# A change to a kernel

A Trainium2 kernel in Tile. Each change is traced through the code before it is run; then its result is given, and at the end why.

## The kernel

This version passes the check below. Parts that the changes do not touch are left out, as marked.

~~~python
import itertools
import math
from contextlib import ExitStack
import numpy as np
import concourse.bass as bass
import concourse.tile as tile
from concourse import mybir
from concourse._compat import with_exitstack
from concourse.masks import make_identity
F32 = mybir.dt.float32
AF = mybir.ActivationFunctionType
ALU = mybir.AluOpType
AX = mybir.AxisListType
PSUM = bass.MemoryType.PSUM
P = 128
D = 256
T = 1024
NT = T // P
# ... lines 19 to 21 left out
NH, HD, DR = 16, 16, 32
NPAIR = NH // 2
KD = HD + DR
VW = HD + 1
SCALE = 1.0 / math.sqrt(HD + DR)
QS = -SCALE
LOW, HIGH = 1e-30, 1e10
TURN = 1e17
DEPTH, HEADS, DH, WINDOW = 2, 8, 64, 128
INNER = HEADS * DH
HID = int(D * 4 * 2 / 3)
HCH = [(i, min(P, HID - i)) for i in range(0, HID, P)]
NHC = len(HCH)
CH = 512
NCH = T // CH
class Evacuate:
    def __init__(self, nc, pattern):
        self.nc, self.pattern, self.n = nc, pattern, 0
    def __call__(self, out, in_):
# ... lines 41 to 44 left out
        else:
            self.nc.scalar.copy(out, in_)
# ... lines 47 to 74 left out
):
    nc = tc.nc
    B = x.shape[0]
    const = ctx.enter_context(tc.tile_pool(name="const", bufs=1))
    dram = ctx.enter_context(tc.tile_pool(name="dram", bufs=1, space=bass.MemoryType.DRAM))
    ident = const.tile([P, P], F32, name="ident")
    make_identity(nc, ident)
    half = const.tile([P, 16], F32, name="half")
    nc.gpsimd.memset(half, -0.5)
    x2d = [dram.tile([P, NT, D], F32, tag=f"x2d{b}", name=f"x2d{b}") for b in range(B)]
# ... lines 85 to 88 left out
    def norm_some(xt, n, dst, off, wide, tag, small, psum, evac, b):
# ... lines 90 to 92 left out
            nc.vector.bn_stats(st, xt[:, t, :])
            nc.vector.bn_aggr(mv[:, t, :], st)
        ve = small.tile([P, n], F32, tag="ve", name=f"ve{b}")
        nc.vector.tensor_scalar(ve, mv[:, :, 1], EPS, None, ALU.add)
        rstd = small.tile([P, n], F32, tag="rstd", name=f"rstd{b}")
        rsqrt(rstd, ve, n)
        for g in range(n // 4):
            xn = wide.tile([P, 4, D], F32, tag=tag, name=f"xn{b}_{g}")
            for i in range(4):
                t = 4 * g + i
                nc.vector.tensor_scalar(
                    xn[:, i, :], xt[:, t, :], mv[:, t, 0:1], rstd[:, t : t + 1], ALU.subtract, ALU.mult
                )
            for c in range(2):
                ps = psum.tile([P, 512], F32, tag="mm", name=f"psn{b}_{g}_{c}")
                for i in range(4):
                    nc.tensor.transpose(ps[:, i * P : (i + 1) * P], xn[:, i, c * P : (c + 1) * P], ident)
                evac(dst[:, c, off + g * 512 : off + (g + 1) * 512], ps)
    def mla(ctx: ExitStack, verdict):
        wp = ctx.enter_context(tc.tile_pool(name="w_mla", bufs=1))
        p1 = ctx.enter_context(tc.tile_pool(name="p1", bufs=1))
        even = ctx.enter_context(tc.tile_pool(name="even", bufs=1))
        xp = ctx.enter_context(tc.tile_pool(name="x_mla", bufs=3))
        odd = ctx.enter_context(tc.tile_pool(name="odd", bufs=1))
        late = ctx.enter_context(tc.tile_pool(name="late", bufs=1))
        small = ctx.enter_context(tc.tile_pool(name="small1", bufs=2))
        pscore = ctx.enter_context(tc.tile_pool(name="pscore", bufs=2, space=PSUM))
        pacc = ctx.enter_context(tc.tile_pool(name="pacc", bufs=1, space=PSUM))
        psum = ctx.enter_context(tc.tile_pool(name="psum1", bufs=2, space=PSUM))
        of = (even, odd)
        on_v, on_a = Evacuate(nc, "v"), Evacuate(nc, "a")
        HALF = [slice(n * 512, (n + 1) * 512) for n in range(2)]
        def load_x(b):
            xt = xp.tile([P, NT, D], F32, tag="x", name=f"x{b}")
            for g in range(2):
                nc.sync.dma_start(
                    xt[:, 4 * g : 4 * g + 4, :],
# ... lines 130 to 135 stand in the diff
        wqrope = wp.tile([P, 2, DR], F32, name="wqrope")
        wkrope = wp.tile([P, DR], F32, name="wkrope")
        nc.scalar.dma_start(wqrope, W_q_rope.rearrange("(c p) d -> p c d", p=P))
        nc.scalar.dma_start(wkrope, W_k_rope)
        tab = wp.tile([P, 2, T], F32, name="tab")
        nc.scalar.dma_start(tab, rope_tab)
        wqnat = wp.tile([P, 2, D], F32, name="wqnat")
        nc.sync.dma_start(wqnat, W_q.rearrange("(c p) d -> p c d", p=P))
        wknat = wp.tile([P, D], F32, name="wknat")
        nc.sync.dma_start(wknat, W_k_up)
        wv = wp.tile([P, D], F32, name="wv")
        nc.sync.dma_start(wv, W_v_up)
        wout = late.tile([P, 2, D], F32, name="wout")
        nc.sync.dma_start(wout, W_o.rearrange("(c p) d -> p c d", p=P))
        wqr = wp.tile([P, 2, P], F32, name="wqr")
        wkr = wp.tile([P, 1, P], F32, name="wkr")
        HR = DR // 2
        for dst, src, plain in ((wqr, wqrope, (1, 1, 0, 0)), (wkr, wkrope.unsqueeze(1), (1, 0, 1, 0))):
            for n, same in enumerate(plain):
                for a in range(2):
# ... lines 156 to 172 stand in the diff
            nc.gpsimd.memset(t[:, :, : NH * VW].rearrange("p t (h d) -> p t h d", d=VW)[..., HD:], 1.0)
            nc.gpsimd.memset(t[:, :, NH * VW :], 1.0)
            vs.append(t)
        ers = [late.tile([P, 1280 + 2048 * c], F32, name=f"er{c}") for c in range(2)]
        most = wp.tile([P, B * 12], F32, name="most")
        least = wp.tile([P, B * 12], F32, name="least")
# ... lines 179 to 184 stand in the diff
                b = self.b
                if part == 0:
                    if n == 0:
                        self.found = []
                    self.mv = small.tile([P, 4, 2], F32, tag="mv", name=f"mv{b}_{n}")
                mv = self.mv
                st = small.tile([P, 2, 6], F32, tag="bnst", name=f"bnst{b}_{n}_{part}")
                for i in range(2):
                    nc.vector.bn_stats(st[:, i], self.x[:, 4 * n + 2 * part + i, :])
                for i in range(2):
                    nc.vector.bn_aggr(mv[:, 2 * part + i, :], st[:, i])
                if part == 0:
                    return
                ve = small.tile([P, 4], F32, tag="ve", name=f"ve{b}_{n}")
                nc.vector.tensor_scalar(ve, mv[:, :, 1], EPS, None, ALU.add)
                rstd = small.tile([P, 4], F32, tag="rstd", name=f"rstd{b}_{n}")
                rsqrt(rstd, ve, 4)
                self.found.append((mv, rstd))
            def normalise(self, n, part):
                mv, rstd = self.found[n]
                if part == 0:
                    if n == 0:
                        self.xn = []
                    self.xn.append(p1.tile([P, 4, D], F32, tag="xn", name=f"xn{self.b}_{n}", bufs=3))
                xn = self.xn[n]
                for i in (2 * part, 2 * part + 1):
                    nc.vector.tensor_scalar(
                        xn[:, i, :], self.x[:, 4 * n + i, :], mv[:, i, 0:1], rstd[:, i : i + 1],
                        ALU.subtract, ALU.mult,
                    )
            def turn(self, n):
                if n == 0:
                    self.xnT = p1.tile([P, 2, T], F32, tag="xnT", name=f"xnT{self.b}")
# ... lines 218 to 269 stand in the diff
                )
# ... lines 271 to 284 stand in the diff
                if q0 == kb * P:
                    nc.gpsimd.affine_select(
                        out=er[:, :P], in_=er[:, :P], pattern=[[1, P]],
                        compare_op=ALU.is_ge, fill=0.0, base=0, channel_multiplier=-1,
                    )
            def start(self):
                b = self.b
# ... lines 292 to 338 stand in the diff
                    self.onat[:, 4 * c : 4 * c + 4, 4 * g : 4 * g + 4, :], ps[:, :, :, :HD],
# ... lines 340 to 400 stand in the diff
        line, done = [], []
        with tc.manual_schedule(engines={E.PE, E.DVE, E.Activation, E.Pool}):
            for b in range(B + 1):
                for step in range(len(units) if b < B else 9):
# ... lines 405 to 425 stand in the diff
        nc.vector.tensor_scalar(ok[:, 1, :], least, 1 / TURN, None, ALU.is_ge)
        verdict.add(ok.rearrange("p m n -> p (m n)"), "turn")
    ST = CH // P
    NF = HID // P
    FULL = NF * P
    REST = HID - FULL
    def local(ctx: ExitStack, verdict):
        wa = ctx.enter_context(tc.tile_pool(name="w_att", bufs=1))
        small = ctx.enter_context(tc.tile_pool(name="small3", bufs=4))
        px = ctx.enter_context(tc.tile_pool(name="l_x", bufs=3))
        pxT = ctx.enter_context(tc.tile_pool(name="l_xT", bufs=2))
        p1 = ctx.enter_context(tc.tile_pool(name="l1", bufs=1))
        p2 = ctx.enter_context(tc.tile_pool(name="l2", bufs=2))
        ppair = [ctx.enter_context(tc.tile_pool(name="pair0", bufs=1, space=PSUM))]
        psum = ctx.enter_context(tc.tile_pool(name="psum3", bufs=3, space=PSUM))
        ppair.append(ctx.enter_context(tc.tile_pool(name="pair1", bufs=1, space=PSUM)))
        pacc = ctx.enter_context(tc.tile_pool(name="pacc3", bufs=1, space=PSUM))
        evac = Evacuate(nc, "a")
        ones = p1.tile([P, 32], F32, name="ones_l")
        nc.gpsimd.memset(ones, 1.0)
        rest_hid = p1.tile([P, CH], F32, name="rest_hid")
        nc.gpsimd.memset(rest_hid, 0.0)
        nc.gpsimd.memset(rest_hid[32:64], 1.0)
        stats = p1.tile([P, 2, B * DEPTH * NT], F32, name="stats")
        xs = [dram.tile([P, NT, D], F32, tag=f"xs{b}", name=f"xs{b}") for b in range(B)]
        ys = [dram.tile([T + 1, D], F32, tag=f"y{i}", name=f"y{i}") for i in range(3)]
        zero = p1.tile([1, P], F32, name="zero")
        nc.gpsimd.memset(zero, 0.0)
        for y in ys:
            nc.sync.dma_start(y[0:1, P:], zero)
        H = DH // 2
        def load_attention(l):
            w = {}
            w["qkv"] = wa.tile([P, 2, 3 * INNER], F32, tag="qkv", name=f"l_qkv{l}")
            nc.sync.dma_start(w["qkv"], wqkv[l].rearrange("(c p) e -> p c e", p=P))
            for name, src in (("cos", xpos_cos), ("sin", xpos_sin)):
# ... lines 462 to 464 left out
                for i, sc_ in enumerate((q_scale, k_scale)):
# ... lines 466 to 470 left out
                nc.vector.tensor_tensor(
                    w[name], w[name], f.unsqueeze(1).to_broadcast([P, NT, 2, DH]), ALU.mult
                )
            return w
        def load_o(l):
            w = wa.tile([P, 4, D], F32, tag="o", name=f"l_o{l}")
# ... lines 477 to 484 left out
        def load_mlp(l):
# ... lines 486 to 488 left out
            w["2"] = wa.tile([P, NF + 1, D], F32, tag="2", name=f"l_2{l}")
# ... lines 490 to 508 left out
            with nc.allow_non_contiguous_dma(reason="columns of biases, once"):
# ... lines 510 to 521 left out
        def load_x2(b, n):
            xt = p1.tile([P, ST, D], F32, tag="x2", name=f"x2_{b}_{n}")
            nc.sync.dma_start(xt, x2d[b][:, ST * n : ST * n + ST])
            return xt
        def statistics(t, key):
# ... lines 527 to 532 left out
            nc.vector.tensor_scalar(ve, mv[:, :, 1], EPS, None, ALU.add)
# ... lines 534 to 536 left out
        def normalise(t, found):
            mv, rstd = found
            for i in range(ST):
                nc.vector.tensor_scalar(
                    t[:, i, :], t[:, i, :], mv[:, i, 0:1], rstd[:, i : i + 1], ALU.subtract, ALU.mult
                )
        def turn(dst, off, t, key, w=None):
            for c in range(2):
                ps = psum.tile([P, CH], F32, tag="mm", name=f"pst{key}_{c}")
                for i in range(ST):
                    nc.tensor.transpose(ps[:, i * P : (i + 1) * P], t[:, i, c * P : (c + 1) * P], ident)
                if w is None:
                    evac(dst[:, c, off : off + CH], ps)
                else:
                    nc.scalar.activation(
                        dst[:, c, off : off + CH], ps, AF.Identity, scale=w["gain"][:, c : c + 1],
                        bias=w["shift"][:, c : c + 1],
                    )
        def stream(b, l):
            xs_ = px.tile([P, NT, D], F32, tag="xs", name=f"xs{b}_{l}")
            parts = [slice(ST * n, ST * n + ST) for n in range(NCH)]
            for part in parts:
                nc.sync.dma_start(xs_[:, part], (xs if l else x2d)[b][:, part])
            yield
            if l == 0:
                found = [statistics(xs_[:, part], f"s{b}_{n}") for n, part in enumerate(parts)]
            yield
            if l == 0:
                for part, f in zip(parts, found):
                    normalise(xs_[:, part], f)
            yield
            xT = pxT.tile([P, 2, T + 1], F32, tag="xT", name=f"xT{b}_{l}")
            nc.gpsimd.memset(xT[:, 1, 0:1], 0.0)
            for n in range(NCH):
                turn(xT, 1 + n * CH, xs_[:, parts[n]], f"s{b}_{l}_{n}")
                yield xs_, xT
        qT = p1.tile([P, 4, T], F32, name="qT")
        pairs = [pool.tile([P, 4, 2 * P], F32, name=f"pair{i}") for i, pool in enumerate(ppair)]
# ... lines 575 to 577 left out
        class Pass:
            def __init__(self, n, l, b, w, x_, xT):
                self.n, self.l, self.b, self.w, self.x_, self.xT = n, l, b, w, x_, xT
                self.y = ys[n % 3]
                self.hs, self.rot, self.vs, self.kTs, self.pts, self.oTs = {}, {}, {}, {}, {}, {}
# ... lines 583 to 586 left out
            def qk(self, i):
# ... lines 588 to 599 left out
                nc.vector.tensor_tensor(t1, qk, A[:, i].unsqueeze(2).to_broadcast([P, 2, HEADS, DH]), ALU.mult)
                t2 = p1.tile([P, 2, HEADS, DH], F32, tag="t2", name=f"t2{key}")
                for lo, hi in ((0, H), (H, 0)):
                    nc.vector.tensor_tensor(
                        t2[:, :, :, lo : lo + H], qk[:, :, :, hi : hi + H],
                        S[:, i, :, lo : lo + H].unsqueeze(2).to_broadcast([P, 2, HEADS, H]), ALU.mult,
                    )
                ss = small.tile([P, 2, HEADS], F32, tag="ss", name=f"ss{key}")
                nc.vector.tensor_reduce(ss, sq, AX.X, ALU.add)
# ... lines 609 to 611 left out
                nc.gpsimd.tensor_tensor(t1, t1, t2, ALU.add)
                nc.gpsimd.tensor_tensor(t1, t1, rn.unsqueeze(3).to_broadcast([P, 2, HEADS, DH]), ALU.mult)
                self.rot[i] = t1
            def v(self, i):
                key = self.key(i)
                pv = psum.tile([P, INNER], F32, tag="mm", name=f"pv{key}")
# ... lines 618 to 623 left out
            def transposes(self, i):
                key = self.key(i)
                self.kTs[i] = p1.tile([P, 4, P], F32, tag="kT", name=f"kT{key}", bufs=2)
                r = self.rot.pop(i)
                for n, dst in ((0, qT[:, :, i * P : (i + 1) * P]), (1, self.kTs[i])):
                    ps = psum.tile([P, 4, P], F32, tag="mm", name=f"psq{key}_{n}")
                    flat = r[:, n].rearrange("p h d -> p (h d)")
                    for c in range(4):
                        nc.tensor.transpose(ps[:, c, :], flat[:, c * P : (c + 1) * P], ident)
                    evac(dst, ps)
            def scores(self, i):
                n = 2 if i + 1 < NT else 1
                kT = self.kTs.pop(i)
                self.pts[i] = []
                for g in range(2):
                    key = f"{self.key(i)}_{g}"
                    flat = next(turns)
                    for c in range(2):
                        for j in range(2):
                            rows = slice(64 * j, 64 * j + DH)
                            for t in range(4):
                                keys = slice(32 * t, 32 * t + 32)
                                q0, q1 = 32 * t, min(32 * t + 32 + P, n * P)
                                nc.tensor.matmul(
                                    flat[keys, 2 * j + c, q0:q1], kT[rows, 2 * g + c, keys],
                                    qT[rows, 2 * g + c, i * P + q0 : i * P + q1], start=True, stop=True,
                                )
                    pt = p1.tile([P, 4, 2 * P], F32, tag="pt", name=f"pt{key}", bufs=5)
                    nc.scalar.activation(pt[:, :, : n * P], flat[:, :, : n * P], AF.Exp, scale=-1.0)
                    nc.gpsimd.affine_select(
                        out=pt[:, :, :P], in_=pt[:, :, :P], pattern=[[0, 4], [1, P]],
                        compare_op=ALU.is_ge, fill=0.0, base=0, channel_multiplier=-1,
                    )
                    if n == 2:
                        nc.gpsimd.affine_select(
                            out=pt[:, :, P:], in_=pt[:, :, P:], pattern=[[0, 4], [-1, P]],
                            compare_op=ALU.is_ge, fill=0.0, base=0, channel_multiplier=1,
                        )
                    self.pts[i].append(pt)
            def values(self, i):
                key, vs, pts, oTs = self.key(i), self.vs, self.pts, self.oTs
                blocks = [(i - 1, P)] if i else []
                blocks.append((i, 0))
                o = pacc.tile([P, 2, 2, P], F32, tag="acc", name=f"o{key}")
                s = psum.tile([P, 2, P], F32, tag="mm", name=f"s{key}")
                for g in range(2):
                    for a in range(3):
                        for m, off in blocks:
                            for j in range(4):
                                h = 4 * g + j
                                rows = slice(32 * j, 32 * j + 32)
                                if a < 2:
                                    left = vs[m][:, h * DH + a * 32 : h * DH + a * 32 + 32]
                                nc.tensor.matmul(
                                    o[rows, g, a, :] if a < 2 else s[rows, g, :],
                                    left if a < 2 else ones,
                                    pts[m][g][:, 2 * (j % 2) + j // 2, off : off + P],
                                    start=(m == blocks[0][0]), stop=(m == i),
                                )
                rs = p2.tile([P, 2, P], F32, tag="lrs", name=f"rs{key}")
                nc.vector.reciprocal(rs, s)
                if i % 2 == 0:
                    oTs[i // 2] = p2.tile([P, 4, 2 * P], F32, tag="oT", name=f"oT{key}")
                at = self.n * NT + i
                nc.vector.tensor_reduce(stats[:, 1, at : at + 1], s, AX.XY, ALU.add)
                nc.vector.tensor_tensor(
                    oTs[i // 2][:, :, (i % 2) * P : (i % 2 + 1) * P].rearrange("p (g a) q -> p g a q", g=2),
                    o, rs.unsqueeze(2).to_broadcast([P, 2, 2, P]), ALU.mult,
                )
                nc.vector.tensor_reduce(stats[:, 0, at : at + 1], rs, AX.XY, ALU.add)
                if i:
                    del vs[i - 1], pts[i - 1]
            def output(self, n):
                oT = self.oTs.pop(n)
                x_, y, key = self.x_, self.y, f"{self.b}_{self.l}"
                two = slice(2 * n, 2 * n + 2)
                ps = psum.tile([P, 2, D], F32, tag="mm", name=f"psw{key}_{n}")
                for i in range(2):
                    for c in range(4):
                        nc.tensor.matmul(
                            ps[:, i, :], oT[:, c, i * P : (i + 1) * P], self.w["o"][:, c, :],
                            start=(c == 0), stop=(c == 3),
                        )
                nc.vector.tensor_tensor(x_[:, two], ps, x_[:, two], ALU.add)
                rows = slice(2 * n * P, (2 * n + 2) * P)
                nc.sync.dma_start(y[rows, :P].rearrange("(t p) d -> p t d", p=P), x_[:, two, :P])
                rows = slice(2 * n * P + 1, (2 * n + 2) * P + 1)
                nc.sync.dma_start(y[rows, P:].rearrange("(t p) d -> p t d", p=P), x_[:, two, P:])
                m, o = divmod(2 * n + 2, ST)
                if o == 0:
                    self.hs[m - 1] = p2.tile([P, ST, D], F32, tag="h", name=f"h{key}_{m - 1}")
                    rows = slice((m - 1) * CH, m * CH)
# ... lines 716 to 733 left out
        def mlp():
# ... lines 735 to 741 left out
            for k, (q, n) in enumerate(chunks):
# ... lines 743 to 746 left out
                    ps = psum.tile([P, CH], F32, tag="mm", name=f"ag{key}_{i}")
# ... lines 748 to 773 left out
                for g in range(ST // 2):
                    two = slice(ST * n + 2 * g, ST * n + 2 * g + 2)
                    ps = psum.tile([P, 2, D], F32, tag="mm", name=f"psy{key}_{g}")
                    for t in range(2):
                        cols = slice((2 * g + t) * P, (2 * g + t + 1) * P)
# ... lines 779 to 782 left out
                    part = slice(ST * n + 2 * g, ST * n + 2 * g + 2)
                    if l + 1 < DEPTH:
                        nc.sync.dma_start(xs[b][:, part], x_[:, part])
                    else:
                        rows = slice(n * CH + 2 * g * P, n * CH + (2 * g + 2) * P)
# ... lines 788 to 808 left out
        for _ in range(3 + NCH):
# ... lines 810 to 812 left out
        units = mlp()
# ... lines 814 to 820 left out
        with tc.manual_schedule(engines={E.PE, E.DVE, E.Activation, E.Pool}):
            for step in range(windows + LAG):
# ... lines 823 to 830 left out
                late = step < windows and n and i == 0 and b == 0
# ... lines 832 to 860 left out
    def general_mla(ctx: ExitStack):
        wp = ctx.enter_context(tc.tile_pool(name="w_mla", bufs=1))
        xp = ctx.enter_context(tc.tile_pool(name="x_mla", bufs=2))
        p1 = ctx.enter_context(tc.tile_pool(name="p1", bufs=1))
        p2 = ctx.enter_context(tc.tile_pool(name="p2", bufs=2))
        small = ctx.enter_context(tc.tile_pool(name="small1", bufs=4))
        psum = ctx.enter_context(tc.tile_pool(name="psum1", bufs=3, space=PSUM))
# ... lines 868 to 877 left out
        wkvd = wp.tile([P, 2, P], F32, name="wkvd")
# ... lines 879 to 883 left out
        wq = wp.tile([P, 2, NPAIR, P], F32, name="wq")
        wk = wp.tile([P, NPAIR, P], F32, name="wk")
# ... lines 886 to 888 left out
        with nc.allow_non_contiguous_dma(reason="weights, once"):
            for c in range(2):
                rows = slice(c * P, (c + 1) * P)
# ... lines 892 to 914 left out
        wv = wp.tile([P, D], F32, name="wv")
        nc.sync.dma_start(wv, W_v_up)
        wout = wp.tile([P, 2, D], F32, name="wout")
        nc.sync.dma_start(wout, W_o.rearrange("(c p) d -> p c d", p=P))
        mask = wp.tile([P, T], F32, name="mask")
# ... lines 920 to 924 left out
        def rope(dst, wa, wb, rhs, scale, name):
            k = len(rhs)
            for n in range(2):
                cols = slice(n * 512, (n + 1) * 512)
                parts = []
                for w, tab, s in ((wa, cosT, "a"), (wb, sinT, "b")):
                    ps = psum.tile([P, 512], F32, tag="mm", name=f"ps{name}{s}{n}")
# ... lines 932 to 937 left out
        for b in range(B):
            xnT = p2.tile([P, 2, T], F32, tag="xnT", name=f"xnT{b}")
            norm_transposed(xt, xnT, 0, p2, "xn", small, psum, evac, f"a{b}")
            ckvT = p2.tile([P, T], F32, tag="ckvT", name=f"ckvT{b}")
            for n in range(2):
                cols = slice(n * 512, (n + 1) * 512)
                ps = psum.tile([P, 512], F32, tag="mm", name=f"psc{b}_{n}")
# ... lines 945 to 947 left out
            rq = p2.tile([P, T], F32, tag="rq", name=f"rq{b}")
            rope(rq, [wqa[:, 0, :], wqa[:, 1, :]], [wqb[:, 0, :], wqb[:, 1, :]],
                 [xnT[:, 0, :], xnT[:, 1, :]], QS, f"q{b}_")
            rk = p2.tile([P, T], F32, tag="rk", name=f"rk{b}")
# ... lines 952 to 954 left out
                ps = psum.tile([P, 512], F32, tag="mm", name=f"psv{b}_{g}")
# ... lines 956 to 963 left out
            for pr in range(NPAIR):
                qp = p2.tile([P, T], F32, tag="qp", name=f"qp{b}_{pr}")
                kp = p2.tile([P, T], F32, tag="kp", name=f"kp{b}_{pr}")
                for n in range(2):
                    cols = slice(n * 512, (n + 1) * 512)
                    ps = psum.tile([P, 512], F32, tag="mm", name=f"psk{b}_{pr}_{n}")
                    nc.tensor.matmul(ps, wk[:, pr, :], ckvT[:, cols], start=True, stop=True)
                    nc.vector.tensor_tensor(kp[:, cols], ps, rk[:, cols], ALU.add)
                    ps = psum.tile([P, 512], F32, tag="mm", name=f"psq{b}_{pr}_{n}")
# ... lines 973 to 977 left out
                acc = psum.tile([P, NT, 2, HD], F32, tag="acc", name=f"acc{b}_{pr}", bufs=1)
                sums = small.tile([P, NT, 2], F32, tag="sums", name=f"sums{b}_{pr}")
                for qt in range(NT):
                    nk = (qt + 1) * P
                    scs = []
                    for j in range(2):
                        rows = slice(64 * j, 64 * j + KD)
                        sc = psum.tile([P, T], F32, tag="big", name=f"sc{b}_{pr}_{qt}_{j}", bufs=2)
# ... lines 986 to 991 left out
                    for j, sc in enumerate(scs):
                        h = 2 * pr + j
                        key = f"{b}_{h}_{qt}"
                        pt = p2.tile([P, T], F32, tag="p", name=f"p{key}", bufs=3)
# ... lines 996 to 1006 left out
                            ps = psum.tile([P, 512], F32, tag="mm", name=f"pst{key}_{g0}")
# ... lines 1008 to 1025 left out
            for t in range(NT):
                ps = psum.tile([P, 512], F32, tag="mm", name=f"pso{b}_{t}")
                for c in range(2):
                    nc.tensor.transpose(ps[:, c * P : (c + 1) * P], onat[:, t, c * P : (c + 1) * P], ident)
                oT = p2.tile([P, 2, P], F32, tag="oT", name=f"oT{b}_{t}")
                evac(oT.rearrange("p c t -> p (c t)"), ps[:, :D])
                ps = psum.tile([P, 512], F32, tag="mm", name=f"psx{b}_{t}")
# ... lines 1033 to 1086 left out
    def general_local(ctx: ExitStack):
        p1 = ctx.enter_context(tc.tile_pool(name="f1", bufs=1))
        p2 = ctx.enter_context(tc.tile_pool(name="f2", bufs=2))
        p3 = ctx.enter_context(tc.tile_pool(name="f3", bufs=3))
        small = ctx.enter_context(tc.tile_pool(name="small2", bufs=4))
        psum = ctx.enter_context(tc.tile_pool(name="psum2", bufs=3, space=PSUM))
        evac = Evacuate(nc, "va")
        mask = p1.tile([P, 2, WINDOW], F32, name="mask2")
# ... lines 1095 to 1115 left out
        def window(l, b, w, xT, before):
# ... lines 1117 to 1126 left out
            pv = psum.tile([P, INNER], F32, tag="mm", name=f"pv{key}")
# ... lines 1128 to 1154 left out
            for i, pool in ((0, p2), (1, p3)):
                ps = psum.tile([P, 4, P], F32, tag="mm", name=f"psq{key}_{i}")
                flat = rot[:, i].rearrange("p h d -> p (h d)")
# ... lines 1158 to 1166 left out
            acc = psum.tile([P, HEADS, DH], F32, tag="acc", name=f"acc{key}", bufs=1)
            sums = small.tile([P, HEADS], F32, tag="wsums", name=f"sums{key}")
            for g in range(2):
                sc = psum.tile([P, 4, 2, WINDOW], F32, tag="big", name=f"sc{key}_{g}", bufs=2)
# ... lines 1171 to 1189 left out
                    ps = psum.tile([P, 4, P], F32, tag="mm", name=f"pst{key}_{g}_{i0}")
# ... lines 1191 to 1210 left out
                oT = p1.tile([P, 4, CH], F32, tag="oT", name=f"oT{b}_{l}_{n}")
                for i in range(CH // P):
                    kv, o = window(l, b, n * (CH // P) + i, xT, kv)
                    ps = psum.tile([P, 4, P], F32, tag="mm", name=f"pso{b}_{l}_{n}_{i}")
# ... lines 1215 to 1219 left out
                    ps = psum.tile([P, CH], F32, tag="mm", name=f"psw{b}_{l}_{n}_{m}")
# ... lines 1221 to 1233 left out
                mu = psum.tile([P, CH], F32, tag="mm", name=f"mu{key}")
# ... lines 1235 to 1241 left out
                var = psum.tile([P, 4], F32, tag="mm", name=f"var{key}")
# ... lines 1243 to 1255 left out
                rb = psum.tile([P, CH], F32, tag="mm", name=f"rb{key}")
# ... lines 1257 to 1278 left out
                    ps = psum.tile([P, CH], F32, tag="mm", name=f"psy{key}_{o}")
# ... lines 1280 to 1296 left out
                ps = psum.tile([P, 2, D], F32, tag="mm", name=f"psf{b}_{g}")
# ... lines 1298 to 1337 left out
    with tc.tile_pool(name="psum_v", bufs=1, space=PSUM) as psum:
        ps = psum.tile([1, 1], F32, name="psbad")
        nc.tensor.matmul(ps, bad, column, start=True, stop=True)
        nc.vector.tensor_copy(count, ps)
    taken = nc.values_load(count[0:1, 0:1], min_val=0, max_val=P)
    with tc.If(taken > 0):
        with ExitStack() as one:
            general_mla(one)
        with ExitStack() as weights:
# ... lines 1347 to 1349 left out
            with tc.tile_pool(name="rawtables", bufs=1) as tmp:
# ... lines 1351 to 1368 left out
    scale = base[None, :] ** ((t.astype(np.float64) - T // 2) / (WINDOW // 2))[:, None]
# ... lines 1370 to 1373 left out
    for tab in (c2, s2):
# ... lines 1375 to 1384 left out
def _build(inputs):
    import concourse.bacc as bacc
    nc = bacc.Bacc("TRN2", target_bir_lowering=False, num_devices=1)
    arrays, args = {}, []
    for name, a in [(n, inputs[n]) for n in _INS] + list(_tables().items()):
        a = np.ascontiguousarray(a)
        arrays[f"in_{name}_dram"] = a
        args.append(
            nc.dram_tensor(f"in_{name}_dram", a.shape, mybir.dt.from_np(a.dtype), kind="ExternalInput").ap()
# ... lines 1394 to 1404 left out
~~~

## The check

Each version is built for the chip and then run in the instruction-level simulator with its race detector on. The run must end, and the outputs must be finite and agree with the reference within bounds. A version can fail by a data race, a semaphore race, a deadlock, NaN or inf, wrong values, a read of memory that it has not written, or a refusal by the build. The simulator fills memory that was never written with NaN and refuses most reads of bytes that still belong to an earlier tile. Tile gives a tile its slot at its first write; tiles of one tag take their slots in the order in which the code first writes them, while other ready work may be reordered; a deadlock over slots is found when the kernel is built.

## Change 1, to the kernel above

~~~diff
--- before.py
+++ after.py
@@ -130,6 +130,13 @@
                     x[b, g * 512 : (g + 1) * 512].rearrange("(t p) d -> p t d", p=P),
                 )
             return xt
+        QUARTER = [slice(32 * n, 32 * n + 32) for n in range(4)]
+        def times(out, w, rhs, start, stop):
+            for four in QUARTER:
+                nc.tensor.matmul(out[four], w[:, four], rhs, start=start, stop=stop)
+        def flip(out, t):
+            for four in QUARTER:
+                nc.tensor.transpose(out[four], t[:, four], ident)
         first = load_x(0)
         wkvd = wp.tile([P, 2, P], F32, name="wkvd")
         nc.scalar.dma_start(wkvd, W_kv_down.rearrange("(c p) d -> p c d", p=P))
@@ -156,17 +163,21 @@
                     lo = (a if same else 1 - a) * HR
                     nc.scalar.copy(dst[:, :, n * DR + a * HR : n * DR + a * HR + HR], src[:, :, lo : lo + HR])
         wq = wp.tile([P, 2, 2, 4, 2, HD], F32, name="wq")
-        wk = wp.tile([P, 2, 2, 4, 2, HD], F32, name="wk")
-        nc.gpsimd.memset(wk, 0.0)
+        wk = wp.tile([P, 2, 4, 2, HD], F32, name="wk")
+        mask = wp.tile([P, 2], F32, name="mask")
+        for e in range(2):
+            nc.vector.tensor_reduce(
+                mask[:, e : e + 1], ident.rearrange("p (r e d) -> p r e d", e=2, d=HD)[:, :, e, :], AX.XY, ALU.add
+            )
         for m in range(2):
             for e in range(2):
                 cols = slice(128 * m + 64 * e, 128 * m + 64 * e + 64)
                 nc.scalar.copy(
                     wq[:, :, m, :, e, :], wqnat[:, :, cols].rearrange("p c (r d) -> p c r d", d=HD)
                 )
-                nc.scalar.copy(wk[:, m, e, :, e, :], wknat[:, cols].rearrange("p (r d) -> p r d", d=HD))
+                nc.scalar.copy(wk[:, m, :, e, :], wknat[:, cols].rearrange("p (r d) -> p r d", d=HD))
         wq = wq.rearrange("p c m r e d -> p c m (r e d)")
-        wk = wk.rearrange("p m e r f d -> p (m e) (r f d)")
+        wk = wk.rearrange("p m r e d -> p m (r e d)")
         vs = []
         for i in range(2):
             t = of[i].tile([P, NT, NH * VW + 32 - VW], F32, name=f"v{i}")
@@ -179,6 +190,7 @@
         class Batch:
             def __init__(self, b):
                 self.b = b
+                self.sums = {}
             def load(self):
                 self.x = load_x(self.b) if self.b else first
             def statistics(self, n, part):
@@ -218,52 +230,56 @@
                 for c in range(2):
                     ps = psum.tile([P, 512], F32, tag="mm", name=f"psn{self.b}_{n}_{c}")
                     for i in range(4):
-                        nc.tensor.transpose(
-                            ps[:, i * P : (i + 1) * P], self.xn[n][:, i, c * P : (c + 1) * P], ident
-                        )
+                        flip(ps[:, i * P : (i + 1) * P], self.xn[n][:, i, c * P : (c + 1) * P])
                     on_a(self.xnT[:, c, HALF[n]], ps)
-            def dense(self, name, ws, rhs, n):
-                ps = psum.tile([P, 512], F32, tag="mm", name=f"{name}{self.b}_{n}")
-                for c, w in enumerate(ws):
-                    nc.tensor.matmul(ps, w, rhs[c][:, HALF[n]], start=(c == 0), stop=(c == len(ws) - 1))
-                return ps
-            def down(self, n):
-                if n == 0:
+            def dense(self, name, ws, rhs, n, c):
+                if c == 0:
+                    self.sums[name, n] = psum.tile([P, 512], F32, tag="mm", name=f"{name}{self.b}_{n}")
+                ps = self.sums[name, n]
+                times(ps, ws[c], rhs[c][:, HALF[n]], c == 0, c == len(ws) - 1)
+                return self.sums.pop((name, n)) if c == len(ws) - 1 else None
+            def down(self, n, c):
+                if n == c == 0:
                     self.xnc = [self.xnT[:, 0, :], self.xnT[:, 1, :]]
                     self.ckvT = p1.tile([P, T], F32, tag="ckvT", name=f"ckvT{self.b}")
-                on_a(self.ckvT[:, HALF[n]], self.dense("psc", [wkvd[:, 0, :], wkvd[:, 1, :]], self.xnc, n))
-            def rope_q(self, n):
-                if n == 0:
+                ps = self.dense("psc", [wkvd[:, 0, :], wkvd[:, 1, :]], self.xnc, n, c)
+                if ps is not None:
+                    on_a(self.ckvT[:, HALF[n]], ps)
+            def rope_q(self, n, c):
+                if n == c == 0:
                     self.rq = p1.tile([P, T], F32, tag="rq", name=f"rq{self.b}")
-                ps = self.dense("psrq", [wqr[:, 0, :], wqr[:, 1, :]], self.xnc, n)
-                nc.vector.tensor_tensor(self.rq[:, HALF[n]], ps, tab[:, 0, HALF[n]], ALU.mult)
+                ps = self.dense("psrq", [wqr[:, 0, :], wqr[:, 1, :]], self.xnc, n, c)
+                if ps is not None:
+                    nc.vector.tensor_tensor(self.rq[:, HALF[n]], ps, tab[:, 0, HALF[n]], ALU.mult)
             def rope_k(self, n):
                 if n == 0:
                     self.rk = p1.tile([P, T], F32, tag="rk", name=f"rk{self.b}")
-                ps = self.dense("psrk", [wkr[:, 0, :]], [self.ckvT], n)
+                ps = self.dense("psrk", [wkr[:, 0, :]], [self.ckvT], n, 0)
                 nc.vector.tensor_tensor(self.rk[:, HALF[n]], ps, tab[:, 1, HALF[n]], ALU.mult)
-            def query(self, m, n):
-                if m == n == 0:
+            def query(self, m, n, c):
+                if m == 0 and n == 1 and c == 0:
                     self.q = of[self.b % 2].tile([P, 2, T], F32, tag="q", name=f"q{self.b}")
-                on_a(
-                    self.q[:, m, HALF[n]],
-                    self.dense(f"psq{m}_", [wq[:, 0, m, :], wq[:, 1, m, :]], self.xnc, n),
-                )
-            def keys(self, g):
-                if g == 0:
-                    self.k = []
-                k = of[self.b % 2].tile([P, T], F32, tag=f"k{g}", name=f"k{self.b}_{g}")
-                for n in range(2):
-                    on_a(k[:, HALF[n]], self.dense(f"psk{g}_", [wk[:, g, :]], [self.ckvT], n))
-                self.k.append(k)
+                ps = self.dense(f"psq{m}_", [wq[:, 0, m, :], wq[:, 1, m, :]], self.xnc, n, c)
+                if ps is not None:
+                    on_a(self.q[:, m, HALF[n]], ps)
+            def keys(self, m, n):
+                if n == 0:
+                    if m == 0:
+                        self.k = []
+                    for e in range(2):
+                        g = 2 * m + e
+                        self.k.append(of[self.b % 2].tile([P, T], F32, tag=f"k{g}", name=f"k{self.b}_{g}"))
+                ps = self.dense(f"psk{m}_", [wk[:, m, :]], [self.ckvT], n, 0)
+                for e in range(2):
+                    nc.scalar.activation(
+                        self.k[2 * m + e][:, HALF[n]], ps, AF.Identity, scale=mask[:, e : e + 1]
+                    )
             def value(self, g):
                 self.v = vs[self.b % 2]
                 ps = psum.tile([P, 512], F32, tag="mm", name=f"psv{self.b}_{g}")
                 for i in range(2):
                     t = 2 * g + i
-                    nc.tensor.matmul(
-                        ps[:, i * D : (i + 1) * D], self.ckvT[:, t * P : (t + 1) * P], wv, start=True, stop=True
-                    )
+                    times(ps[:, i * D : (i + 1) * D], self.ckvT[:, t * P : (t + 1) * P], wv, True, True)
                 on_v(
                     self.v[:, 2 * g : 2 * g + 2, : NH * VW].rearrange("p a (h d) -> p a h d", h=NH)[..., :HD],
                     ps.rearrange("p (a h d) -> p a h d", a=2, h=NH),
@@ -271,14 +287,16 @@
             def block(self, c, kb):
                 q0 = max(c * 512, kb * P)
                 w = (c + 1) * 512 - q0
-                at = sum(min(512, (c + 1) * 512 - i * P) for i in range(kb))
+                at = 0
+                for i in list(range(4 * c + 1)) + [4 * c + 1, 4 * c + 3, 4 * c + 2]:
+                    if i == kb:
+                        break
+                    at += (c + 1) * 512 - max(c * 512, i * P)
                 return q0, w, ers[c][:, at : at + w]
             def rotary(self, c, kb):
                 q0, w, er = self.block(c, kb)
                 ps = psum.tile([P, 512], F32, tag="mm", name=f"psR{self.b}_{c}_{kb}")
-                nc.tensor.matmul(
-                    ps[:, :w], self.rk[:, kb * P : (kb + 1) * P], self.rq[:, q0 : q0 + w], start=True, stop=True
-                )
+                times(ps[:, :w], self.rk[:, kb * P : (kb + 1) * P], self.rq[:, q0 : q0 + w], True, True)
                 n = 12 * self.b + 8 * (1 - c) + kb
                 nc.scalar.activation(er, ps[:, :w], AF.Exp, scale=SCALE, accum_out=most[:, n : n + 1])
                 nc.vector.tensor_reduce(least[:, n : n + 1], er, AX.X, ALU.min)
@@ -292,47 +310,57 @@
                 self.onat = late.tile([P, NT, NH, HD], F32, tag="onat", name=f"onat{b}")
                 self.rs = small.tile([P, NT, NH], F32, tag="rs", name=f"rs{b}")
                 self.acc = {}
-            def scores(self, c, g, kb):
-                q0, w, _ = self.block(c, kb)
-                pts = []
-                for i in range(2):
-                    key = f"{self.b}_{c}_{g}_{kb}_{i}"
-                    sc = pscore.tile([P, 2, 512], F32, tag="sc", name=f"sc{key}")
-                    for j in range(2):
-                        rows = slice(64 * i + 32 * j, 64 * i + 32 * j + 32)
+            def scores(self, key, parts):
+                two = [pscore.tile([P, 2, 512], F32, tag="sc", name=f"sc{self.b}_{key}_{i}") for i in range(2)]
+                lo = 0
+                for c, g, kb in parts:
+                    q0, w, _ = self.block(c, kb)
+                    for n in range(4):
+                        rows = slice(32 * n, 32 * n + 32)
                         nc.tensor.matmul(
-                            sc[:, j, :w], self.k[g][rows, kb * P : (kb + 1) * P],
+                            two[n // 2][:, n % 2, lo : lo + w], self.k[g][rows, kb * P : (kb + 1) * P],
                             self.q[rows, g // 2, q0 : q0 + w], start=True, stop=True,
                         )
-                    pts.append((sc, late.tile([P, 2, 512], F32, tag="pt", name=f"pt{key}", bufs=6)))
-                for sc, pt in pts:
-                    nc.scalar.activation(pt[:, :, :w], sc[:, :, :w], AF.Exp, scale=SCALE)
-                return [pt for _, pt in pts]
-            def turned(self, c, g, kb, pts):
+                    lo += w
+                pts = []
+                for i, sc in enumerate(two):
+                    pt = late.tile([P, 2, 512], F32, tag="pt", name=f"pt{self.b}_{key}_{i}", bufs=6)
+                    nc.scalar.activation(pt, sc, AF.Exp, scale=SCALE)
+                    pts.append(pt)
+                return pts
+            def turned(self, parts, pts):
+                c, g, kb = parts[0]
                 _, w, er = self.block(c, kb)
+                if len(parts) == 2 and parts[1][1] == g:
+                    er = ers[c][:, sum(512 for i in range(4 * c + 1)) :][:, :512]
+                    w = 512
                 er = er.unsqueeze(1)
                 for pt in pts:
-                    nc.vector.tensor_tensor(pt[:, :, :w], pt[:, :, :w], er.to_broadcast([P, 2, w]), ALU.mult)
-            def values(self, c, g, kb, pts):
-                q0, w, _ = self.block(c, kb)
-                if kb == 0:
-                    self.acc[g] = pacc.tile([P, 512], F32, tag=f"acc{g % 2}", name=f"acc{self.b}_{c}_{g}")
-                for n in range(4):
-                    h = 4 * g + n
-                    nc.tensor.matmul(
-                        self.acc[g][32 * n : 32 * n + 32, q0 - c * 512 :], self.v[:, kb, h * VW : h * VW + 32],
-                        pts[n // 2][:, n % 2, :w], start=(kb == 0), stop=(kb == 4 * c + 3),
-                    )
-                if kb == 4 * c + 3:
-                    oT = late.tile([P, 512], F32, tag="oaT", name=f"oaT{self.b}_{c}_{g}", bufs=2)
-                    on_a(oT, self.acc.pop(g))
-                    return oT
+                    t = pt.rearrange("p j (s w) -> p (j s) w", w=w)
+                    nc.vector.tensor_tensor(t, t, er.to_broadcast([P, 1024 // w, w]), ALU.mult)
+            def values(self, parts, pts):
+                lo, ended = 0, []
+                for c, g, kb in parts:
+                    q0, w, _ = self.block(c, kb)
+                    if kb == 0:
+                        self.acc[g] = pacc.tile([P, 512], F32, tag=f"acc{g % 2}", name=f"acc{self.b}_{c}_{g}")
+                    for n in range(4):
+                        h = 4 * g + n
+                        nc.tensor.matmul(
+                            self.acc[g][32 * n : 32 * n + 32, q0 - c * 512 :],
+                            self.v[:, kb, h * VW : h * VW + 32], pts[n // 2][:, n % 2, lo : lo + w],
+                            start=(kb == 0), stop=(kb == 4 * c + 3),
+                        )
+                    lo += w
+                    if kb == 4 * c + 3:
+                        oT = late.tile([P, 512], F32, tag="oaT", name=f"oaT{self.b}_{c}_{g}", bufs=2)
+                        on_a(oT, self.acc.pop(g))
+                        ended.append((c, g, oT))
+                return ended
             def finished(self, c, g, oT):
                 ps = psum.tile([P, 4, 4, 32], F32, tag="mm", name=f"pst{self.b}_{c}_{g}")
                 for i in range(4):
-                    nc.tensor.transpose(
-                        ps[:, i].rearrange("p h d -> p (h d)"), oT[:, i * P : (i + 1) * P], ident
-                    )
+                    flip(ps[:, i].rearrange("p h d -> p (h d)"), oT[:, i * P : (i + 1) * P])
                 r = self.rs[:, 4 * c : 4 * c + 4, 4 * g : 4 * g + 4]
                 nc.vector.reciprocal(r, ps[:, :, :, HD])
                 nc.vector.tensor_tensor(
@@ -340,61 +368,81 @@
                     r.unsqueeze(3).to_broadcast([P, 4, 4, HD]), ALU.mult,
                 )
             def out_turn(self, t):
-                if t == 0:
-                    self.oTs = {}
+                if t == 4:
+                    self.oTs, self.adds = {}, {}
+                elif t == 0:
                     verdict(self.rs.rearrange("p t h -> p (t h)"), f"a{self.b}")
                 ps = psum.tile([P, 4, P], F32, tag="mm", name=f"pso{self.b}_{t}")
                 for i in range(4):
                     flat = self.onat[:, t + i // 2].rearrange("p h d -> p (h d)")
-                    nc.tensor.transpose(ps[:, i, :], flat[:, (i % 2) * P : (i % 2 + 1) * P], ident)
+                    flip(ps[:, i, :], flat[:, (i % 2) * P : (i % 2 + 1) * P])
                 self.oTs[t] = late.tile([P, 4, P], F32, tag="oT", name=f"oT{self.b}_{t}", bufs=2)
                 on_a(self.oTs[t], ps)
-            def out_add(self, t):
-                oT = self.oTs.pop(t)
-                ps = psum.tile([P, 2, D], F32, tag="mm", name=f"psx{self.b}_{t}")
-                for i in range(2):
-                    for c in range(2):
-                        nc.tensor.matmul(
-                            ps[:, i], oT[:, 2 * i + c, :], wout[:, c, :], start=(c == 0), stop=(c == 1)
-                        )
-                two = slice(t, t + 2)
-                nc.vector.tensor_tensor(self.x[:, two, :], ps, self.x[:, two, :], ALU.add)
-                nc.sync.dma_start(x2d[self.b][:, two], self.x[:, two, :])
+            def out_add(self, t, i):
+                if i == 0:
+                    self.adds[t] = psum.tile([P, 2, D], F32, tag="mm", name=f"psx{self.b}_{t}")
+                ps = self.adds[t]
+                for c in range(2):
+                    times(ps[:, i], self.oTs[t][:, 2 * i + c, :], wout[:, c, :], c == 0, c == 1)
+                if i == 1:
+                    del self.oTs[t], self.adds[t]
+                    two = slice(t, t + 2)
+                    nc.vector.tensor_tensor(self.x[:, two, :], ps, self.x[:, two, :], ALU.add)
+                    nc.sync.dma_start(x2d[self.b][:, two], self.x[:, two, :])
         beside = {}
         def at(step, who, name, *args):
             beside.setdefault(step, []).append((who, name, args))
-        for i in range(4):
-            at(i, 0, "rotary", 0, i)
-            at(4 + i, -1, "out_turn", 2 * i)
-            at(5 + i, -1, "out_add", 2 * i)
-        at(0, 1, "load")
-        for n in range(2):
-            for part in range(2):
-                at(9 + 2 * n + part, 1, "statistics", n, part)
-                at(12 + 2 * n + part, 1, "normalise", n, part)
-            at(16 + 2 * n, 1, "turn", n)
-            at(17 + 2 * n, 1, "down", n)
-            at(20 + n, 1, "rope_q", n)
-            for m in range(2):
-                at(22 + 2 * m + n, 1, "query", m, n)
-            at(30 + n, 1, "rope_k", n)
-        for i in range(4):
-            at(26 + i, 1, "keys", i)
-            at(40 + i, 1, "value", i)
-        for i in range(8):
-            at(32 + i, 1, "rotary", 1, i)
+        for step, who, *what in (
+            (0, 1, "load"), (0, 0, "query", 1, 1, 0), (0, 0, "query", 1, 1, 1),
+            (1, 0, "value", 2),
+            (2, 0, "keys", 1, 0),
+            (3, 0, "keys", 1, 1), (3, 1, "statistics", 0, 0),
+            (4, -1, "out_turn", 0), (4, 0, "query", 0, 0, 0), (4, 1, "statistics", 0, 1),
+            (5, -1, "out_add", 0, 0), (5, -1, "out_turn", 2), (5, 1, "statistics", 1, 0),
+            (6, -1, "out_add", 0, 1), (6, 0, "query", 0, 0, 1),
+            (7, -1, "out_add", 2, 0), (7, 1, "statistics", 1, 1),
+            (8, -1, "out_add", 2, 1), (8, 0, "value", 3),
+            (9, 0, "query", 1, 0, 0), (9, 1, "normalise", 0, 0),
+            (10, 0, "query", 1, 0, 1), (10, 0, "rotary", 0, 3), (10, 1, "normalise", 0, 1),
+            (11, 0, "rotary", 0, 0),
+            (12, 0, "rotary", 0, 2), (12, 1, "turn", 0), (12, 1, "normalise", 1, 0),
+            (13, 1, "down", 0, 0), (13, 1, "normalise", 1, 1),
+            (14, 1, "down", 0, 1),
+            (15, 0, "rotary", 0, 1),
+            (16, 1, "turn", 1),
+            (17, 1, "down", 1, 0),
+            (18, 1, "down", 1, 1), (18, 1, "rope_q", 0, 0),
+            (19, 1, "rope_q", 0, 1),
+            (20, 1, "rope_q", 1, 0), (20, 1, "rope_k", 0),
+            (21, 1, "rope_q", 1, 1),
+            (22, 1, "rope_k", 1), (22, 1, "query", 0, 1, 0),
+            (23, 1, "query", 0, 1, 1),
+            (24, 1, "keys", 0, 0), (24, 1, "value", 0),
+            (25, 1, "value", 1),
+            (26, 1, "keys", 0, 1),
+            (27, 1, "rotary", 1, 0),
+            (28, 1, "rotary", 1, 1),
+            (29, 1, "rotary", 1, 2), (29, 1, "rotary", 1, 7),
+            (30, 0, "out_turn", 4), (30, 1, "rotary", 1, 3),
+            (31, 0, "out_add", 4, 0), (31, 1, "rotary", 1, 6),
+            (32, 0, "out_add", 4, 1), (32, 0, "out_turn", 6),
+            (33, 1, "rotary", 1, 4),
+            (34, 0, "out_add", 6, 0), (34, 1, "rotary", 1, 5),
+            (35, 0, "out_add", 6, 1),
+        ):
+            at(step, who, *what)
         batches = [Batch(b) for b in range(B)]
         def do(b, step, only=(-1, 0, 1)):
             for who, name, args in beside.get(step, []):
                 if who in only and 0 <= b + who < B:
                     getattr(batches[b + who], name)(*args)
-        units = [
-            (c, 2 * pair + i, kb)
-            for c in (1, 0)
-            for pair in range(2)
-            for kb in range(4 * c + 4)
-            for i in range(2)
-        ]
+        units = []
+        for c in (1, 0):
+            for g in (0, 2):
+                k0 = 4 * c
+                units += [[(c, i, kb)] for kb in range(k0 + 1) for i in (g, g + 1)]
+                units.append([(c, g, k0 + 2), (c, g + 1, k0 + 2)])
+                units += [[(c, i, k0 + 1), (c, i, k0 + 3)] for i in (g, g + 1)]
         for step in range(len(units)):
             do(-1, step)
         E = mybir.EngineType
@@ -405,21 +453,18 @@
                     if b < B:
                         if step == 0:
                             batches[b].start()
-                        line.append((batches[b], units[step], batches[b].scores(*units[step])))
+                        line.append((batches[b], units[step], batches[b].scores(step, units[step])))
                     if len(line) > 1 or b == B:
                         for bt, unit, pts in line[-2 : -1] if b < B else line[-1:] if step == 0 else []:
-                            bt.turned(*unit, pts)
-                    if len(line) > 2 or b == B:
-                        if line:
-                            bt, unit, pts = line.pop(0)
-                            oT = bt.values(*unit, pts)
-                        else:
-                            oT = None
-                        if done:
-                            bt0, args = done.pop(0)
-                            bt0.finished(*args)
-                        if oT is not None:
-                            done.append((bt, (unit[0], unit[1], oT)))
+                            bt.turned(unit, pts)
+                    ended = []
+                    if len(line) > 2 or b == B and line:
+                        bt, unit, pts = line.pop(0)
+                        ended = [(bt, e) for e in bt.values(unit, pts)]
+                    if done:
+                        bt, e = done.pop(0)
+                        bt.finished(*e)
+                    done += ended
                     do(b, step)
         ok = small.tile([P, 2, B * 12], F32, tag="okr", name="okr", bufs=1)
         nc.vector.tensor_scalar(ok[:, 0, :], most, TURN, None, ALU.is_le)
~~~

### Trace

1. The hunks, in order.
 - `times` and `flip` split each matmul or transpose into four 32-partition output strips.
 - `wk` loses its zeroed half and its memset; a `mask` [P,2] is reduced from `ident`.
 - `Batch` gains `sums`.
 - `dense` takes a `c` and may leave its PSUM tile (tag `mm`) open between two calls. `down`, `rope_q`, `query` and `keys` follow it.
 - `block` lays `ers` out in a new order, with 4c+3 ahead of 4c+2.
 - `scores`, `turned` and `values` take lists of parts that fill 512 columns.
 - `out_add` is split by `i`, and holds an `mm` tile in `adds`.
 - The `beside` table, `units` and the main loop are rewritten.

2. Do the strips in `times` and `flip` address legally? `out[four]` starts at partition 0, 32, 64 or 96, and `w[:, four]` supplies 32 stationary columns, so M=32 fits each column strip. For `flip`, a [128,32] input gives [32,128], which is the shape of `out[four]`. The Trainium skill's PSUM page states that a starting matmul clears the whole bank on the quadrants it writes. In `out_add`, `ps[:, 0]` has finished both `c` before `ps[:, 1]` starts in the same quadrants, so data already summed stays. `dense` runs c=0 with start in all four quadrants, then c=1 without. Sound.

3. Does `mask` select the right rows? Output row of `wk` is 32r+16e+d. The reduction over r and d of `ident[p, (r e d)]` is 1 exactly where p's e bit matches. `scale=mask[:, e : e + 1]` is then an fp32 [P,1] SBUF operand and zeroes the other half, as the former memset did. `ident` is written by `make_identity` earlier. Legal and equivalent.

4. Does the new `ers` order match `turned`? For c=1 the offsets are: kb0..4 at 0 to 2048, kb5 at 2560 (384), kb7 at 2944 (128), kb6 at 3072 (256), ending at 3328, which is `1280 + 2048 * c`. For c=0: 0, 512, 896, 1024, ending at 1280. The unit [(c,i,5),(c,i,7)] reads `[:, 2560:][:, :512]`, which holds kb5 then kb7, in the order in which `lo` advances. The unit [(c,g,6),(c,g+1,6)] has w=256 and `1024 // w` = 4 copies. The parts fill 512 columns every time, so `activation(pt, sc)` reads only written PSUM.

5. Does the accumulation order hold? Per g: kb 0,1,2,3,4,6,5,7. Start is at kb0 over all 512 columns and stop at kb7, which is last. `ended` fires for g and g+1 in separate units. Tag `acc0` for g=2 is first written by values of unit 13 at step 15; its old tile is evacuated at step 13.

6. Unit count: c=1 gives 13 per pair, 26 in all; c=0 gives 5 per pair, 10 in all; 36 units, steps 0 to 35. The table's last step is 35. With b == B, nine steps 0 to 8 run, and `out_add 2, 1` at step 8 is the last needed.

7. Are the values ready? Old `ers[1]` is last read by `turned` of unit 25 at step 26; the next batch's `rotary 1` begins at step 27. `rotary 0` ends at step 15, before `rope_q` at 18 and `rope_k` at 20 renew `rq` and `rk`. `xnT` is read by `query` until step 10 and renewed at 12. `ckvT` is read until step 8 and renewed at 14. `value 3` at step 8 precedes values of unit 10 at step 12. q for m=1 and c=1 comes at step 0 and is used at 13; keys m=1 come at steps 2 and 3. Each is written before its read.

8. `onat`: t=4..7 is finished at steps 14, 15, 27 and 28, and `out_turn 4` is at step 30, where `oTs` and `adds` are created. Columns t=0..3 finish at the next batch's steps 1 and 2, ahead of `out_turn 0` at step 4.

9. Can the open `mm` tiles exceed two slots? `psum` is `psum1` with `bufs=2`. PSUM is full: `pscore` takes 2×2 banks, `pacc` 2, `psum` 2, which makes 8. The open spans need counting.
 - `query 1,0`: opened at step 9, closed first at step 10 before `rotary`. One held at most.
 - `down 0`: steps 13 to 14, with `finished` in between at step 14. Two.
 - `rope_q 1`: steps 20 to 21, with `rope_k 0` between. Two.
 - `out_add 4`: steps 31 to 32, with `rotary 1,6` and `finished` passing one at a time. Two.
 - `query 0,0`: opened at step 4, closed at step 6. This span is two steps long.

10. That last span by hand, for b=1 with B at least 2. At step 4, `out_turn 0` takes and releases a slot through its evacuation. Then `query(0,0,0)` allocates through `self.sums[name, n] = psum.tile(...)` and writes with start. No reader of it exists until `query(0,0,1)`, so slot A is held.
 At step 5 the list begins `(5, -1, "out_add", 0, 0), (5, -1, "out_turn", 2)`. `out_add(0,0)` makes `self.adds[t] = psum.tile(...)` and writes `ps[:, 0]`, so slot B is held; its reader is the `tensor_tensor` under `if i == 1`, at step 6.
 Next, `out_turn(2)` asks for a third `mm` tile and its `flip` is the first write.

11. Can slot A or B be freed ahead of that `flip`? A needs the matmuls of `query 0,0,1` and then `on_a`; B needs those of `out_add 0,1` and then the add. Both are at step 6, later in program order on PE. The loop is inside `tc.manual_schedule(engines={E.PE, E.DVE, E.Activation, E.Pool})`, which by its name and arguments keeps PE in written order, so they cannot overtake the `flip`. The flip waits for a release that stands behind it on its own queue: a cycle. Step 6 itself would have had room, since `out_add 0,1` closes B first.

12. Does it depend on B? `query` has who=0 and `out_add` who=-1, so both run only for b from 1 to B-1. With B=1 the collision would not occur. The value of B is not printed; `of[self.b % 2]`, `bufs=3` for x and `load` of the next batch are built for several batches. The prologue `do(-1, step)` runs who=1 only, and does not meet it.

13. Weighing: the arithmetic, layout and order of values hold throughout. The one fault is the three live `mm` tiles at step 5 in two slots, certain in written PE order once B is 2 or more, and met while the kernel is being built. The forecast is a slot deadlock; the residual doubt is B=1 or a schedule that lets PE work overtake.

Verdict before the run: it deadlocks (chance of passing: 9 in 100).

### Result

The version deadlocked.

~~~text
DeadlockException: Deadlock detected!
Tile x3_3092 (needed by I-3093, InstDMACopy from kernel.py::128) is waiting for a slot of tag 'x' of pool 'x_mla' (bufs=3); all of that tag's slots are held by x0_107, x1_456, x2_1710.
Tile pso0_2_1927 (needed by I-1928, InstMatmult from kernel.py::139) is waiting for a slot of tag 'mm' of pool 'psum1' (bufs=2); all of that tag's slots are held by psq0_1_0_1888, psx0_0_1918.
If the tiles on a line above must be live at the same time, raise bufs= for their tag or give some of them another tag.
  line 1447, in kernel: nc, arrays = _build(inputs)
  line 1442, in _build: with tile.TileContext(nc) as tc:
~~~

## Trying a fix

Steps 9 to 11 found it. `psq0_1_0` and `psx0_0` are slots A and B, `pso0_2` is the third tile on `mm` (bufs=2); the `x3` line follows, since `x0` awaits later `out_add` calls. Only step 5's order needs changing: `out_turn` 2 before the opening `out_add`.

~~~diff
--- before.py
+++ after.py
@@ -399,5 +399,5 @@
             (3, 0, "keys", 1, 1), (3, 1, "statistics", 0, 0),
             (4, -1, "out_turn", 0), (4, 0, "query", 0, 0, 0), (4, 1, "statistics", 0, 1),
-            (5, -1, "out_add", 0, 0), (5, -1, "out_turn", 2), (5, 1, "statistics", 1, 0),
+            (5, -1, "out_turn", 2), (5, -1, "out_add", 0, 0), (5, 1, "statistics", 1, 0),
             (6, -1, "out_add", 0, 1), (6, 0, "query", 0, 0, 1),
             (7, -1, "out_add", 2, 0), (7, 1, "statistics", 1, 1),
~~~

`out_turn` 2 now takes the slot beside `psq0_1_0` and gives it back through `on_a`; `psx0_0` then takes it and step 6 closes both. Its `onat` columns are finished at step 2, and `oT` still holds two tiles in two slots. Recounting every other open span gives at most two `mm` tiles, with `finished` included. `x0` is released at step 8, before `x3` is due. What remains is a fault at run time that the deadlock hid. Chance of passing: 88 in 100.

The patched version was refused by the build.

~~~text
DOES NOT COMPILE: (Matmult: I-205)Source Kernel "_build:"File "kernel.py",line 139 [INTERNAL_ERROR] [NCC_IBIR151] PSUM partition on transpose matrix multiplication outputs must be 0, got partition 32 instead!
[cut]
~~~

### A second try, on top of the first

The first try cured the deadlock: a schedule was found. The build then refused a fault that it hid. I-205 stands at line 139, `nc.tensor.transpose(out[four], t[:, four], ident)` in `flip`, which the change brought in. `QUARTER` starts its four outputs at partitions 0, 32, 64 and 96, but NCC_IBIR151 demands 0 of a transpose's output and got 32, the second strip. So step 2 was wrong to call the strips sound for `flip`. The rest of the message is cut. A repair that keeps the strips has to turn a strip without transpose mode. A plain matmul with `ident` as moving operand gives the same `t[:, four].T`, and `values` already writes plain matmuls to such strips. Mending `flip` mends all its callers; one whole transpose would give up the strips.

~~~diff
--- before.py
+++ after.py
@@ -137,5 +137,5 @@
         def flip(out, t):
             for four in QUARTER:
-                nc.tensor.transpose(out[four], t[:, four], ident)
+                nc.tensor.matmul(out[four], t[:, four], ident, start=True, stop=True)
         first = load_x(0)
         wkvd = wp.tile([P, 2, P], F32, name="wkvd")
~~~

Each strip is now a plain matmul with one start and stop; its 128 rows and 32 stationary columns are the form that `acc` already uses. Its sums hold one value times 1 and zeros elsewhere, so finite data comes out unchanged; a start clears bits, not the columns already turned. Tiles and slots stay as they were. A NaN or inf would now spread along its row, but the inputs are written and should be finite. A further refusal or a numerical surprise remains possible. Chance of passing: 86 in 100.

The patched version passed the check.

The two runs bear out both causes: with slots freed the build got as far as the refusal, and with plain matmuls it passed, though the patched version was not run on a chip. It cures both faults. It gives up transpose mode, not the strips; every `flip` caller is mended. "Only step 5's order needs changing" was false: `flip` needed mending too. What remained was not "a fault at run time" either, but a refusal by the build. The matmul was never tested without the reordering.

## Why change 1 failed

Two rules decide the case. A PSUM tile that waits for a later entry keeps its slot, so with `bufs=2` no third `mm` tile may be first written while two are open. Before the change `out_add` and the callers of `dense` each closed their tile in one call.

The build also wants the output of this kernel's float32 transposes at PSUM partition 0, as its refusal shows. A plain matmul has no such limit here. The earlier transposes wrote whole tiles from partition 0.

On a chip. The build stops while the instructions are being ordered, so no program exists and nothing reaches a chip.

The trace in hindsight. The forecast of a slot deadlock was right, and steps 10 and 11 decided it. Step 2 was false for `flip`: it checked that the shapes fit, and not whether a transpose may write from partition 32. That did not cause the deadlock, but it was the second fault, which the deadlock hid. Step 13 was therefore false where it called the three live `mm` tiles "The one fault". Recounted and standing: 8 PSUM banks, 36 units, the `ers` offsets ending at 3328 and 1280, and the spans in step 9. Step 11 rested partly on a guess, that PE keeps written order "by its name and arguments"; the deadlock agrees with it. Step 12 left B open; the tile `x3_3092` shows at least four batches, so the doubt about B=1 is settled. The trace missed the wait on tag `x`, which is a consequence.

To carry over. When a change lets a tile, in PSUM or in SBUF, stay open between two entries of a hand-written schedule, list for each step the open tiles of that tag in written order, across all batches that share the step, and compare the count with `bufs` before the first write of each new tile. When it cuts an instruction into partition strips, check the start partition for each kind of instruction: what a float32 matmul could write here, a float32 transpose could not.
